# A change to a kernel

A Trainium2 kernel in raw Bass. Each change is traced through the code before it is run; then its result is given, and at the end why.

## The inputs

From the reference program:

~~~python
kernel_name = 'mk_gps_d2_gnn_r16_e6b60b'
~~~

The reference program's inputs, by name, type and shape:

~~~text
x: float32 [6250, 256]
src: int32 [100000]
dst: int32 [100000]
edge_attr_10: float32 [100000, 10]
edge_attr_4: float32 [100000, 4]
L0_gnn_W1: float32 [256, 1024]
L0_gnn_b1: float32 [1024]
L0_gnn_gamma: float32 [1024]
L0_gnn_beta: float32 [1024]
L0_gnn_W2: float32 [1024, 256]
L0_gnn_b2: float32 [256]
L0_mix_w_norm1: float32 [256]
L0_mix_w_qkv: float32 [256, 768]
L0_mix_w_out: float32 [256, 256]
L0_mix_b_out: float32 [256]
L0_mix_w_norm2: float32 [256]
L0_ffn_router_w1: float32 [256, 128]
L0_ffn_router_b1: float32 [128]
L0_ffn_router_w2: float32 [128, 6]
L0_ffn_router_b2: float32 [6]
L0_ffn_expert_w1: float32 [6, 256, 256]
L0_ffn_expert_b1: float32 [6, 256]
L0_ffn_expert_w2: float32 [6, 256, 256]
L0_ffn_expert_b2: float32 [6, 256]
L0_ffn_expert_w3: float32 [6, 256, 256]
L0_ffn_expert_b3: float32 [6, 256]
L1_gnn_w_00_0: float32 [64, 64]
L1_gnn_w_11_0: float32 [64, 64]
L1_gnn_w_01_1: float32 [64, 64]
L1_gnn_w_10_1: float32 [64, 64]
L1_gnn_fc_w1: float32 [10, 64]
L1_gnn_fc_w2: float32 [64, 1]
L1_mix_Wqkv: float32 [1536, 256]
L1_mix_Wout: float32 [256, 512]
L1_mix_bout: float32 [256]
L1_ffn_Wr: float32 [256, 8]
L1_ffn_br: float32 [8]
L1_ffn_W1: float32 [8, 256, 512]
L1_ffn_b1: float32 [8, 512]
L1_ffn_W2: float32 [8, 512, 256]
L1_ffn_b2: float32 [8, 256]
L1_ffn_gamma: float32 [256]
L1_ffn_beta: float32 [256]
~~~

## The kernel

This version passes the check below. Parts that the changes do not touch are left out, as marked.

~~~python
import math
from contextlib import ExitStack
import concourse.bass as bass
from concourse import mybir
F32 = mybir.dt.float32
I32 = mybir.dt.int32
U32 = mybir.dt.uint32
ALU = mybir.AluOpType
ACT = mybir.ActivationFunctionType
AX = mybir.AxisListType.X
ds = bass.ds
N, D, E = 6250, 256, 100000
P = 128
TN = 125
BN = 2 * TN
NB = N // BN
# ... lines 17 to 35 left out
JOB = 2 * P
# ... lines 37 to 53 left out
        self.sem, self.names, self.at = sem, names, 0
    def done(self, ins, name):
        assert self.names[self.at % len(self.names)] == name, (self.names, self.at, name)
        self.at += 1
        ins.then_inc(self.sem, 1)
    def wait(self, eng, i, name):
        value = i * len(self.names) + self.names.index(name) + 1
        if not isinstance(value, int) or value > 0:
            eng.wait_ge(self.sem, value)
# ... lines 63 to 70 left out
    def wait(self, eng, u, h):
        value = 16 * self.per * (h + 1)
        if not isinstance(value, int) or value > 0:
            eng.wait_ge(self.sems[u], value)
def pipeline(eng, n, stages, unroll=2, loop=True):
    deepest = max(lag for _, lag in stages)
    steps = n + deepest
    first = deepest + unroll
    def one(s, k=None):
        for fn, lag in stages:
            i = s - lag
            if k is not None:
                fn(k * unroll + i, i % unroll, k + i // unroll)
            elif 0 <= i < n:
                fn(i, i % unroll, i // unroll)
    turns = max(0, (n - first) // unroll)
    if turns < 2 or not loop:
        first, turns = steps, 0
    for s in range(min(first, steps)):
        one(s)
    if turns:
        with eng.Fori(0, turns) as k:
            for u in range(unroll):
                one(first + u, k)
    for s in range(first + turns * unroll, steps):
        one(s)
def gps_kernel(nc, A, out):
# ... lines 98 to 119 left out
        def sb(self, name, shape, dt=F32):
            return self.ctx.enter_context(nc.sbuf_tensor(f"{self.name}_{name}", shape, dt))
# ... lines 122 to 124 left out
        def steps(self, name, *names):
            return Steps(self.sem(name), *names)
        def landing(self, name, slots, per=1):
            return Landing([self.sem(f"{name}{u}") for u in range(slots)], per)
    def sb(name, shape, dt=F32):
        return top.enter_context(nc.sbuf_tensor(name, shape, dt))
# ... lines 131 to 138 left out
    with top:
        ps = top.enter_context(nc.psum_tensor("ps", [P, 8, 512], F32))
# ... lines 141 to 156 left out
        HC = HID // P
        store0 = layer0.enter_context(nc.sbuf_tensor("gin_hid", [P, 2 * HC * BN + HC * D], F32))
        hid = store0[:, 0:2 * HC * BN].rearrange("p (u c n) -> p u c n", u=2, c=HC)
        w2 = store0[:, 2 * HC * BN:].rearrange("p (c n) -> p c n", c=HC)
        s_w2 = sem("gin_w2")
        gin_scale = layer0.enter_context(nc.sbuf_tensor("gin_scale", [P, HC], F32))
        gin_bias = layer0.enter_context(nc.sbuf_tensor("gin_bias", [P, HC], F32))
# ... lines 164 to 187 left out
        s_held = {engine: sem(f"held_{engine}") for engine in ("DVE", "PE", "Pool")}
# ... lines 189 to 232 left out
        with p0 as ph:
# ... lines 234 to 262 left out
            with nc.Block(no_gpsimd_drain=True) as block:
# ... lines 264 to 324 left out
                def _(e):
                    for b, at in enumerate(PIECES):
                        shifted.wait(e, b, "shift")
                        for k in range(at.start, at.stop):
                            e.activation(xn[:, k, :], xin[:, k, :], ACT.Identity,
                                         bias=shift[:, k:k + 1], scale=rs[:, 0, k:k + 1]).then_inc(s_normed, 1)
# ... lines 331 to 337 left out
                    def step(ins):
                        chained(e, ins, s_v, box)
# ... lines 340 to 398 left out
        with p3f as ph:
            rows = ph.sb("rows", [TN, NT, D])
# ... lines 401 to 407 left out
            s_rows, s_hot, s_sum, s_add = (ph.sem(n) for n in ("rows", "hot", "sum", "add"))
            s_idx, s_pe, s_dve, s_chain, s_own, s_end = (ph.sem(n) for n in ("idx", "go_pe", "go_dve", "chain", "own", "end"))
            s_lft = ph.sem("lft")
            with nc.Block(no_gpsimd_drain=True) as block:
                @block.sync
                def _(e):
                    some = e.value_load(flag0[0:1, 0:1], min_val=0, max_val=E)
                    with e.If(some > 0):
                        e.wait_ge(s_lft, 3)
                        e.dma_start(left_d, lft[:, :]).then_inc(s_own, 16)
                        e.dma_start(rows[:, :, :], xn_d[0:N, :].rearrange("(t p) f -> p t f", p=TN)).then_inc(s_own, 16)
# ... lines 419 to 443 left out
                            e.sem_inc(s_held["PE"], 1)
# ... lines 445 to 452 left out
                def _(e):
                    some = e.value_load(flag0[0:1, 0:1], min_val=0, max_val=E)
                    with e.If(some > 0):
# ... lines 456 to 461 left out
                        with e.Fori(0, NTILE) as g:
                            e.memset(start[:, :], -float(TN)).then_inc(s_chain, 1)
                            with e.Fori(0, NT) as w:
# ... lines 465 to 467 left out
                                e.tensor_scalar(off[:, :], lft[:, ds(g, 1)], start[:, 0:1], None,
                                                ALU.subtract).then_inc(s_chain, 1)
# ... lines 470 to 492 left out
        def one_hot(e, to, offsets, w=WIN):
# ... lines 494 to 510 left out
        def cols(b, n=1):
            return slice((b % RB) * TN, (b % RB) * TN + n * TN)
        with g1 as ph:
# ... lines 514 to 612 left out
            s_m, s_one, s_eps = ph.sem("m"), ph.sem("one"), ph.sem("eps")
# ... lines 614 to 620 left out
            roots = ph.steps("roots", "root")
# ... lines 622 to 661 left out
            with nc.Block() as block:
                @block.sync
                def _(e):
# ... lines 665 to 677 left out
                    def load_xn(i):
                        xrs.wait(e, i - 2, "t1")
                        heavy.wait(e, i - 2, "sums")
# ... lines 681 to 705 left out
                    def load_rest(i):
                        for k, name in enumerate(("00_0", "11_0", "01_1", "10_1")):
                            for half in (LO, HI):
                                e.dma_start(parts[half, k, :], A[f"L1_gnn_w_{name}"]).then_inc(s_parts, 16)
# ... lines 710 to 718 left out
                    def load_attr(i):
# ... lines 720 to 726 left out
                        e.dma_start(w2[:, :, :], chunked(A["L0_gnn_W2"])).then_inc(s_w2, 16)
# ... lines 728 to 739 left out
                def _(e):
                    def gather(k):
                        if k % 2 == 0:
                            summed.wait(e, k // 2 - GB, "sums")
# ... lines 744 to 749 left out
                def _(e):
                    for part in counts:
                        e.activation(part, iota[0:TN, 0:1].unsqueeze(2).broadcast_to(part.shape), ACT.Copy).then_inc(s_clear, 1)
# ... lines 753 to 767 left out
                    def acts_q(i):
                        proj.wait(e, i, "q")
                        feat.wait(e, i - 1, "q")
                        bank = ps[:, 5, 0:2 * BN].rearrange("p (c n) -> p c n", c=DC)
# ... lines 772 to 780 left out
                    def square(i):
                        hsum.wait(e, i, "h")
                        roots.wait(e, i - AR, "root")
# ... lines 784 to 787 left out
                    def root(i):
# ... lines 789 to 792 left out
                        roots.done(e.activation(rr[:, i % AR, :], ss[:, i % AR, :], ACT.Sqrt,
                                                bias=eps[0:TN, 0:1], scale=1.0 / D), "root")
# ... lines 795 to 816 left out
                    def copy_emb(i):
                        eturn.wait(e, i, "turn")
                        hidden.wait(e, i - 2, "hid")
                        ecopy.done(e.activation(embT[:, i % 2, :], ps[0:UU * K1, 2, 0:P], ACT.Copy), "embT")
                    def do_silu(i):
                        hidden.wait(e, i, "hid")
# ... lines 823 to 833 left out
                def _(e):
# ... lines 835 to 838 left out
                    def blank_rows(i):
                        heavy.wait(e, NB - 1, "sums")
# ... lines 841 to 856 left out
                    def message_maps(i):
                        e.wait_ge(s_wz, 1)
                        e.wait_ge(s_parts, 8 * 16)
                        for slot, half, k, factor, m in MAPS:
                            e.tensor_scalar(wm[half, slot, m * MUL:(m + 1) * MUL], parts[half, k, :], ALPHA * factor, None, ALU.mult).then_inc(s_wm, 1)
                    def cells_of_edges():
                        turns = [0]
                        def step(ins):
                            chained(e, ins, s_split, turns)
# ... lines 866 to 906 left out
                    def join_heavy(i):
                        heavy.wait(e, i, "sums")
# ... lines 909 to 912 left out
                        joined.done(e.tensor_tensor(to, to, ps[:, 2, 0:DC * HEAVY].rearrange("p (c n) -> p c n", c=DC), ALU.add), "add")
                    def make_hot(n):
                        g, w = n + HP, WINS[n + HP]
                        summed.wait(e, n - HR, "sums")
                        ready.done(one_hot(e, hot[:, n % HR, :, 0:w], rel[:, g, :], w), "hot")
                    places = [e.alloc_register(f"g1_place{k}") for k in range(4)]
                    def accumulate(n):
# ... lines 920 to 924 left out
                        summed.wait(e, min(n | 1, NGL - 1), "sums")
# ... lines 926 to 1001 left out
                    def invert(i):
                        roots.wait(e, i, "root")
# ... lines 1004 to 1057 left out
                    def step(ins):
                        chained(e, ins, s_v, box)
# ... lines 1060 to 1070 left out
                def _(e):
# ... lines 1072 to 1089 left out
                    def sums(g):
# ... lines 1091 to 1238 left out
        class RowNorm:
# ... lines 1240 to 1255 left out
                e.sem_inc(s_held["DVE"], 1)
# ... lines 1257 to 1261 left out
            def roots(self, e, i, u):
                self.stats.wait(e, i, "pre")
                self.root.done(e.tensor_tensor(self.rs[:, u, :], self.pre[:, u, :], neg_half[0:TN, 0:self.tiles],
                                               ALU.pow), "root")
# ... lines 1266 to 1299 left out
        with p5 as ph:
# ... lines 1301 to 1310 left out
            before = ph.sb("before", [TN, TN])
# ... lines 1312 to 1353 left out
            s_ending, s_rows = ph.sem("ending"), ph.sem("rows")
# ... lines 1355 to 1358 left out
            down = ph.steps("down", "rows")
            sums1 = ph.steps("sums", "b2", "x1")
            ln = RowNorm(ph, "ln", ("f0", "f1"))
# ... lines 1362 to 1385 left out
            def pad_rows(e, at, b):
                rows = jobs_d[ds(at, JOB), :].rearrange("(t p) f -> p t f", t=2)
                e.dma_start(rows[:, :, 0:D], blank[:, :, :]).then_inc(s_pad, 16)
                e.dma_start(rows[:, :, D:RW], pad[:, b, :, :]).then_inc(s_pad, 16)
# ... lines 1390 to 1397 left out
            with nc.Block(no_gpsimd_drain=True) as block:
                @block.sync
                def _(e):
# ... lines 1401 to 1407 left out
                    for i in range(NB):
# ... lines 1409 to 1416 left out
                        if i >= 2:
                            down.wait(e, i - 2, "rows")
# ... lines 1419 to 1431 left out
                def _(e):
                    def bn_relu(half):
                        def stage(i):
                            if i >= 2:
                                h_in.wait(e, slot(i), (i - 2) // 2)
                            for c in range(HC // 2 * half, HC // 2 * (half + 1)):
                                relu.done(e.activation(hid[:, slot(i), c, :], hid[:, slot(i), c, :], ACT.Relu,
                                                       bias=gin_bias[:, c:c + 1], scale=gin_scale[:, c:c + 1]), str(c))
# ... lines 1440 to 1457 left out
                    down.wait(e, NB - 1, "rows")
# ... lines 1459 to 1469 left out
                def _(e):
                    e.wait_ge(s_w2, 16)
                    def rows(t, half):
# ... lines 1473 to 1483 left out
                    def turned(i):
                        ln.norm.wait(e, i, "f1")
                        copied.wait(e, i - 1, "cols")
# ... lines 1487 to 1492 left out
                    def router(i):
                        if i == 0:
                            e.wait_ge(s_w, 80)
                        copied.wait(e, i, "cols")
# ... lines 1497 to 1528 left out
                def _(e):
                    e.memset(before[:, :], 1.0).then_inc(s_kv, 1)
# ... lines 1531 to 1557 left out
                def _(e):
                    box = [0]
                    def step(ins):
                        chained(e, ins, s_v, box)
# ... lines 1562 to 1573 left out
                    def x1_of(i):
# ... lines 1575 to 1577 left out
                        down.wait(e, i, "rows")
# ... lines 1579 to 1587 left out
                    def f1_of(i):
                        if i == 0:
                            e.wait_ge(s_spare, 2)
                        ln.root.wait(e, i, "root")
# ... lines 1592 to 1637 left out
                    def place_rows(b, lo, hi):
                        at, n = slice(lo, hi), hi - lo
                        counted.wait(e, b, "before")
# ... lines 1641 to 1693 left out
        with p6 as ph:
# ... lines 1695 to 1701 left out
            to = ph.sb("to", [P, YB, 2], I32)
# ... lines 1703 to 1713 left out
            up = [ph.steps(n, "mm") for n in ("a", "b", "c")]
# ... lines 1715 to 1717 left out
            first = ph.steps("first", "g1", "a")
            mixed = ph.steps("mixed", "b0", "b1")
            ln = RowNorm(ph, "ln", ("s0", "v0", "s1", "v1"), bufs=NB, mv=xm_mv, rs=xm_rs)
# ... lines 1721 to 1731 left out
            def jobs_sync(e):
# ... lines 1733 to 1743 left out
                def store(m):
                    ln.norm.wait(e, m, "v1")
# ... lines 1746 to 1750 left out
            def jobs_scalar(e):
# ... lines 1752 to 1756 left out
                def relu(k, hk):
                    def stage(j, u, h):
                        up[k].wait(e, j, "mm")
                        up[k + 1].wait(e, j - 2, "mm")
                        for c in range(DC):
                            at = BSEC + k * DC + c
                            act[k].done(e.activation(hk[:, u, c, :], ps[:, 2 * k + u, c * JOB:(c + 1) * JOB],
                                                     ACT.Relu, bias=wj[:, j % WB, at:at + 1]), f"c{c}")
                    return stage
                def normed(m):
# ... lines 1767 to 1769 left out
                    for t in range(2 if m < NB - 1 else 1):
                        for name, to, x in (("s", xm[:, r, t, 0:MUL], acc[:, r, t, 0:MUL]),
                                            ("v", xm[:, r, t, MUL:D].rearrange("p (m i) -> p i m", m=3),
                                             acc[:, r, t, MUL:D].rearrange("p (i m) -> p i m", m=3))):
                            ln.norm.done(e.activation(to, x, ACT.Identity, bias=shift[:, r, t:t + 1],
                                                      scale=ln.rs[:, i, t:t + 1]), f"{name}{t}")
# ... lines 1776 to 1779 left out
                def deviation_of(m):
                    ln.stats.wait(e, m, "pre")
                    devs.done(e.activation(dev[:, ORDER5[m], :], ln.pre[:, ORDER5[m], :], ACT.Sqrt), "dev")
# ... lines 1783 to 1787 left out
                def store_ends(m):
                    ln.norm.wait(e, m, "v1")
# ... lines 1790 to 1794 left out
            def jobs_tensor(e):
# ... lines 1796 to 1827 left out
                pipeline(e, NJ, [(layer_c, 3), (layer(1, h1), 2), (layer(0, xT), 1), (turn_x, 0)], loop=False)
            def jobs_gpsimd(e):
# ... lines 1830 to 1837 left out
                def first_gate(m):
                    i, r = ORDER5[m], m % AB
                    z_in.wait(e, m % ZB, m // ZB)
                    ln.norm.wait(e, m - AB, "v1")
                    first.done(e.tensor_scalar(acc[:, r, 1, :], z[:, m % ZB, 0, 1, :],
                                               gates[:, 2 * i + 1, 0:1], None, ALU.mult), "g1")
                    first.wait(e, m, "g1")
                    gated.wait(e, m, "g0")
                    first.done(e.tensor_tensor(acc[:, r, :, :], acc[:, r, :, :],
# ... lines 1847 to 1852 left out
            def jobs_vector(e):
# ... lines 1854 to 1865 left out
                    ids.done(e.tensor_tensor(to[:, j % YB, :], goes[:, j % YB, :], xr[:, j % XB, :, D], ALU.add), "to")
                def add_b3(j, u, h):
                    up[2].wait(e, j, "mm")
                    y_out.wait(e, j % YB, j // YB - 1)
                    ysum.done(e.tensor_tensor(yj[:, j % YB, :, :], ps[:, 4 + u, :].rearrange("p (t f) -> p t f", t=2),
                                              wj[:, j % WB, 3 * WSEC:BSEC].unsqueeze(1).broadcast_to([P, 2, D]),
                                              ALU.add), "y")
                def add_first(m):
                    i, r = ORDER5[m], m % AB
                    z_in.wait(e, m % ZB, m // ZB)
                    ln.norm.wait(e, m - AB, "v1")
                    for t, name in enumerate(first.names):
                        first.done(e.scalar_tensor_tensor(acc[:, r, t, :], z[:, m % ZB, 0, t, :], gates[:, 2 * i + t, 0:1],
                                                          x1s[:, 2 * i + t, :], ALU.mult, ALU.add), name)
                def mix(m):
# ... lines 1881 to 1883 left out
                    for t in range(2):
                        first.wait(e, m, first.names[t] if m == NB - 1 else "a")
# ... lines 1886 to 1888 left out
                def stats_of(m):
                    mixed.wait(e, m, "b1")
                    ln.row_stats(e, m, ORDER5[m], acc[:, m % AB, :, :])
                def shift_of(m):
                    i = ORDER5[m]
                    devs.wait(e, m, "dev")
                    ln.root.done(e.reciprocal(ln.rs[:, i, :], dev[:, i, :]), "root")
                    ln.root.wait(e, m, "root")
                    ln.norm.wait(e, m - AB, "v1")
                    shifted.done(e.scalar_tensor_tensor(shift[:, m % AB, :], ln.mv[:, i, :, 0], -1.0, ln.rs[:, i, :],
                                                        ALU.mult, ALU.mult), "shift")
                    if m == NB - 1:
                        r = m % AB
                        m_out.wait(e, r, m // AB - 1)
                        for name, to, x in (("s1", xm[:, r, 1, 0:MUL], acc[:, r, 1, 0:MUL]),
                                            ("v1", xm[:, r, 1, MUL:D].rearrange("p (m i) -> p i m", m=3),
                                             acc[:, r, 1, MUL:D].rearrange("p (i m) -> p i m", m=3))):
                            ln.norm.done(e.tensor_scalar(to, x, ln.mv[:, i, 1, 0:1], ln.rs[:, i, 1:2],
                                                         ALU.subtract, ALU.mult), name)
# ... lines 1908 to 1919 left out
        def weighted(e, to, hot, weights, j, w=WIN):
            return e.tensor_tensor(to[:, j, 0:4 * w].rearrange("p (k w) -> p k w", k=4),
                                   hot[:, j, :].unsqueeze(1).broadcast_to([P, 4, w]),
                                   weights[:, j, :].unsqueeze(2).broadcast_to([P, 4, w]), ALU.mult)
        def edge_sums(e, bank, rows, hotw, w=WIN, at=0):
            for c in range(DC):
                n = 4 * w if c == 0 else 3 * w
                r = copies(n)
                to = ps[:, bank, at:at + r * n].rearrange("p (r n) -> p r n", r=r)
                at += r * n
                for j in range(2):
                    mm = e.matmul(to, rows[j][:, c * P:(c + 1) * P],
                                  hotw[:, j, c * w:4 * w].unsqueeze(1).broadcast_to([P, r, n]),
                                  start=(j == 0), stop=(j == 1))
            return mm
        def sums_of(bank, w=WIN, at=0):
            at = at + (copies(4 * w) - 1) * 4 * w
            return ps[:, bank, at:at + SL * w].rearrange("p (k n) -> p k n", k=SL)
        def leftover_messages(ph):
# ... lines 1939 to 1958 left out
            s_l, s_rows, s_hot, s_sum, s_add = (ph.sem(n) for n in ("l", "rows", "hot", "sum", "add"))
# ... lines 1960 to 1962 left out
            s_half = ph.sem("half")
            s_pad, s_eT, s_ec, s_hid, s_silu, s_w, s_wz = (ph.sem(n) for n in ("pad", "eT", "ec", "hid", "silu", "w", "wz"))
# ... lines 1965 to 2026 left out
                        e.sem_inc(s_held["PE"], 1)
# ... lines 2028 to 2045 left out
            def vector(e):
                some = e.value_load(flag0[0:1, 0:1], min_val=0, max_val=E)
                wt = wts[:, 0:NTILE, :].rearrange("p (g j) k -> p g j k", j=2)
                with e.If(some > 0):
# ... lines 2050 to 2052 left out
                    with e.Fori(0, NG) as g:
                        e.wait_ge(s_silu, 1)
                        e.tensor_tensor(hwr, hs, w2r[:, :].unsqueeze(1).broadcast_to([P, 2, C1]), ALU.mult).then_inc(s_w, 1)
# ... lines 2056 to 2060 left out
                        e.tensor_tensor(wr[:, :, :], wt[:, ds(g, 1), :, :].rearrange("p g j k -> p (g j) k"),
                                        rad[:, :].unsqueeze(2).broadcast_to([P, 2, 4]), ALU.mult).then_inc(s_w, 1)
                        e.wait_ge(s_w, 4)
                        e.memset(start[:, :], -float(WIN)).then_inc(s_chain, 1)
                        with e.Fori(0, NW) as w:
# ... lines 2066 to 2068 left out
                            e.tensor_scalar(off[:, :], left[:, ds(g, 1), :].rearrange("p g j -> p (g j)"),
                                            start[:, 0:1], None, ALU.subtract).then_inc(s_chain, 1)
# ... lines 2071 to 2099 left out
        XR, FR = 8, 4
        x_out = Landing([sem(f"xo{u}") for u in range(XR)])
        f_out, t_out = (Landing([sem(f"{n}{u}") for u in range(FR)]) for n in ("fo", "to"))
        def second_gather(ph):
# ... lines 2104 to 2119 left out
            half = ph.sb("half", [P, 22 * D])
            wkv = half[:, 0:8 * D].rearrange("p (c n) -> p c n", c=DC)
            kT = half[:, 8 * D:8 * D + 4 * TN].rearrange("p (u c n) -> p u c n", u=2, c=DC)
            sq = half[0:TN, 10 * D:14 * D].rearrange("p (h d) -> p h d", d=HD1)
            v1 = half[0:TN, 14 * D:18 * D].rearrange("p (u n) -> p u n", u=2)
            k1 = half[0:TN, 18 * D:22 * D].rearrange("p (u n) -> p u n", u=2)
# ... lines 2126 to 2138 left out
            xmT = half[:, 0:XI * D].rearrange("p (u f) -> p u f", u=XI)[:, :, 0:DC * TN].rearrange("p u (c n) -> p u c n", c=DC)
            x2 = half[0:TN, XI * D:2 * XI * D].rearrange("p (u f) -> p u f", u=XI)
            xb = half[0:TN, 2 * XI * D:(2 * XI + XB) * D].rearrange("p (u f) -> p u f", u=XB)
            x3 = half[0:TN, (2 * XI + XB) * D:(2 * XI + XB + XR) * D].rearrange("p (u f) -> p u f", u=XR)
# ... lines 2143 to 2152 left out
            hidden = ph.steps("hidden", "hid")
# ... lines 2154 to 2157 left out
            summed = ph.steps("summed", "sums")
# ... lines 2159 to 2173 left out
            rows = ph.steps("rows", "rows")
            biased = ph.steps("biased", "xb")
            sums3 = ph.steps("sums", "s", "x3")
            ln = RowNorm(ph, "ln", ("f",), tiles=1, bufs=XR)
# ... lines 2178 to 2216 left out
            with nc.Block(no_gpsimd_drain=True) as block:
                @block.sync
                def _(e):
# ... lines 2220 to 2247 left out
                    def load(i):
# ... lines 2249 to 2252 left out
                        rows.wait(e, i - XI, "rows")
# ... lines 2254 to 2261 left out
                    def store_f3(i):
                        ln.norm.wait(e, i, "f")
# ... lines 2264 to 2270 left out
                def _(e):
# ... lines 2272 to 2274 left out
                    def gather(g):
                        summed.wait(e, g - GB, "sums")
# ... lines 2277 to 2285 left out
                def _(e):
# ... lines 2287 to 2289 left out
                    def zero(b):
                        rows.wait(e, b - RB, "rows")
                        to = ring[:, :, cols(b)]
                        pads = [ring[:, :, RING1:RING1 + WIN]] if b % RB == 0 else []
                        for part in (*pads, to):
                            ins = e.activation(part, iota[:, 0:1].unsqueeze(2).broadcast_to([P, SL, part.shape[2]]), ACT.Copy)
                        blank.done(ins, "zero")
                    def square(i):
                        sizes.wait(e, i - 1, "sum")
                        dots.wait(e, i - 2, "dots")
                        for q, bank, to, name, copy in ((0, KB, k1, "k", "raw"), (H1, V, v1, "v", "copy")):
                            proj.wait(e, i, name)
                            squares.done(e.activation(sq[:, q:q + H1, :].rearrange("p h d -> p (h d)"), ps[0:TN, bank, :],
                                                      ACT.Square), name)
                            squares.done(e.activation(to[:, i % 2, :], ps[0:TN, bank, :], ACT.Copy), copy)
                    def roots(i):
                        sizes.wait(e, i, "prod")
                        kn.wait(e, i - 2, "k")
                        kroot.done(e.activation(rs[:, i % 2, :], pr[:, i % 2, :], ACT.Sqrt), "root")
                    def deviations(i):
                        ln.stats.wait(e, 2 * i + 1, "pre")
                        ln.norm.wait(e, 2 * i + 1 - XR, "f")
                        at = slice(2 * i % XR, 2 * i % XR + 2)
                        spread_of.done(e.activation(ln.rs[:, at, 0], ln.pre[:, at, 0], ACT.Sqrt), "dev")
# ... lines 2314 to 2319 left out
                    def weigh(g):
# ... lines 2321 to 2323 left out
                        summed.wait(e, g - HR, "sums")
# ... lines 2325 to 2329 left out
                    def copy_emb(i):
                        eturn.wait(e, i, "turn")
                        hidden.wait(e, i - 2, "hid")
                        ecopy.done(e.activation(embT[:, i % 2, :], ps[0:UU * K1, 2, 0:P], ACT.Copy), "embT")
                    def do_silu(i):
                        hidden.wait(e, i, "hid")
# ... lines 2336 to 2339 left out
                    timeline(LAST_STEP, (GROUPS, [(weigh, 3)]), (RAD, [(do_silu, 7), (copy_emb, 3)]), (ZERO, [(zero, 0)]),
                             (KV, [(square, 8), (roots, 11)]), (PAIRS, [(deviations, 10)]), (F3, [(copy, 5)]))
                @block.vector
                def _(e):
# ... lines 2344 to 2347 left out
                    def mask(i):
                        e.memset(same[:, :], 0.0).then_inc(s_z, 1)
                        e.wait_ge(s_z, 1)
                        for q in range(2):
                            qs = slice(q * HD1, (q + 1) * HD1)
                            e.memset(same[qs, qs], 1.0 / N).then_inc(s_z, 1)
                    def centre(i):
# ... lines 2355 to 2358 left out
                        e.scalar_tensor_tensor(heads, means[:, :].unsqueeze(2).broadcast_to([P, DC * 2 * H1, HD1]),
                                               -1.0 / HD1, heads, ALU.mult, ALU.add).then_inc(s_p, 1)
                    def make_hot(g):
                        if g == 0:
                            e.wait_ge(s_in, 32)
                        summed.wait(e, g - HR, "sums")
# ... lines 2365 to 2371 left out
                    def radial(i):
# ... lines 2373 to 2378 left out
                        rads.done(e.tensor_tensor(hwr[:, :, :], hs[:, i % 2, :, :],
                                                  w2r[:, :].unsqueeze(1).broadcast_to([P, UU, C1]), ALU.mult), "mul")
# ... lines 2381 to 2385 left out
                    def scale_weights(i):
# ... lines 2387 to 2390 left out
                        scaled.done(e.tensor_tensor(wr[:, n % 2, 0:k, :], wts[:, n * P:n * P + k, :],
                                                    ps[:, 2, 0:k].unsqueeze(2).broadcast_to([P, k, 4]), ALU.mult), "wr")
                    places = [e.alloc_register(f"g2_place{k}") for k in range(4)]
                    def accumulate(g):
# ... lines 2395 to 2398 left out
                        summed.wait(e, last_of(g), "sums")
# ... lines 2400 to 2405 left out
                        added.done(e.tensor_tensor(to, to, sums_of(bank_of(g)[0], w, bank_of(g)[1]), ALU.add), "add")
# ... lines 2407 to 2425 left out
                    def scale_k(i):
# ... lines 2427 to 2432 left out
                        kn.done(e.tensor_tensor(heads, heads,
                                                rs[:, u, :].unsqueeze(2).broadcast_to([TN, H1, HD1]), ALU.mult), "k")
                    def mix_masked(i):
                        e.wait_ge(s_z, 3)
                        dots.wait(e, NT - 1, "dots")
                        e.tensor_tensor(acc[:, :, :], ps[:, DOTS, :].rearrange("p (j d) -> p j d", j=IC),
                                        same[:, :].unsqueeze(1).broadcast_to([P, IC, P]), ALU.mult).then_inc(s_f, 1)
# ... lines 2440 to 2460 left out
                    def x3_of(i):
                        r = i % XR
                        rows.wait(e, i, "rows")
# ... lines 2464 to 2470 left out
                        ln.row_stats(e, i, r, x3[:, r:r + 1, :])
                    def f3_of(i):
                        if i % 2 == 0:
                            at = slice(i % XR, i % XR + 2)
                            spread_of.wait(e, i // 2, "dev")
                            ln.root.done(e.reciprocal(ln.rs[:, at, 0], ln.rs[:, at, 0]), "root")
                        ln.root.wait(e, i // 2, "root")
                        turn.wait(e, i - FR, "turn")
                        f_out.wait(e, i % FR, i // FR - 1)
                        ln.norm.done(ln.scaled(e, i % XR, 0, f3[:, i % FR, :], x3[:, i % XR, :]), "f")
# ... lines 2481 to 2486 left out
                def _(e):
# ... lines 2488 to 2490 left out
                    def sums(g):
# ... lines 2492 to 2495 left out
                        summed.done(edge_sums(e, bank_of(g)[0], [got[:, 2 * (g % GB) + j, :] for j in range(2)],
                                              hotw[:, g % HR, :, :], WINS[g], bank_of(g)[1]), "sums")
# ... lines 2498 to 2508 left out
                    def hidden_of(i):
# ... lines 2510 to 2513 left out
                        hidden.done(e.matmul(ps[:, 7, 0:UU * C1], embT[:, i % 2, :],
                                             w1b[:, :, :].rearrange("p u c -> p (u c)"), start=True, stop=True), "hid")
# ... lines 2516 to 2521 left out
                    def project(i):
# ... lines 2523 to 2525 left out
                        for bank, name, at in ((KB, "k", 0), (V, "v", INNER)):
                            squares.wait(e, i - 1, "raw" if name == "k" else "copy")
                            for c in range(DC):
                                mm = e.matmul(ps[0:TN, bank, :], kT[:, i % 2, c, :], wkv[:, c, at:at + INNER],
                                              start=(c == 0), stop=(c == DC - 1))
                            proj.done(mm, name)
                    def products(i):
                        kn.wait(e, i, "k")
                        squares.wait(e, i, "copy")
                        for j in range(IC):
                            js = slice(j * P, (j + 1) * P)
# ... lines 2537 to 2553 left out
                    def product(i):
# ... lines 2555 to 2564 left out
                        for k in range(SL):
                            mm = e.matmul(to[:, FILLED[k]], ring[:, k, cols(i)], wm[:, k, FILLED[k]], start=False, stop=(k == SL - 1))
                        rows.done(mm, "rows")
                    def turned(i):
                        ln.norm.wait(e, i, "f")
# ... lines 2570 to 2576 left out
                    timeline(LAST_STEP, (GROUPS, [(sums, LEAD)]), (RAD, [(hidden_of, 5), (turn_emb, 1)]), (CHUNKS, [(turn_radial, 11)]),
# ... lines 2578 to 2583 left out
        with p11 as ph:
            FC = F1 // P
            w1 = ph.sb("w1", [P, 2, DC, F1])
            w2 = ph.sb("w2", [P, 2, FC, D])
            b1 = ph.sb("b1", [P, 2, FC])
            bias = ph.sb("bias", [TN, D])
# ... lines 2590 to 2594 left out
            s_in, s_b1, s_w2, s_sc, s_v, s_e, s_pe, s_sel = (
                ph.sem(n) for n in ("in", "b1", "w2", "sc", "v", "e", "pe", "sel"))
            s_w1 = [ph.sem(f"w1_{k}") for k in range(3)]
            W1_PARTS = [(0, slice(0, F1 // 2)), (0, slice(F1 // 2, F1)), (1, slice(0, F1))]
            flat = wts[:, :, :].rearrange("p r k -> p (r k)")
            mean = flat[:, 0:DC]
            lg, ex, rw, rank = (flat[0:1, DC + k * NE1:DC + (k + 1) * NE1] for k in range(4))
            at = DC + 4 * NE1
            keys, rest = (flat[0:1, at + k * NE1:at + (k + 1) * NE1] for k in range(2))
            best = flat[0:1, at + 3 * NE1:at + 3 * NE1 + 2].rearrange("p (k a) -> p k a", k=2)
            first = flat[0:1, at + 3 * NE1 + 2:at + 3 * NE1 + 4].rearrange("p (k a) -> p k a", k=2)
            one = flat[0:1, at + 3 * NE1 + 4:at + 3 * NE1 + 5]
            gate = flat[0:1, at + 3 * NE1 + 6:at + 3 * NE1 + 8]
# ... lines 2608 to 2613 stand in the diff
            y = ph.sb("y", [TN, 2, 2, D])
            c_in, f_in, x_in, y_out = (ph.landing(n, 2) for n in ("ci", "fi", "xi", "yo"))
# ... lines 2616 to 2625 stand in the diff
                    for landing, n in ((x_out, XR), (f_out, FR), (t_out, FR)):
                        for u in range(n):
                            landing.wait(e, u, (NT - 1 - u) // n)
                    def load_columns(i, u, h):
                        up.wait(e, i - 2, BANKS[-1])
                        c_in.start(e.dma_start(f3T[:, u, :, :], f3T_d[ds(i * 2, 2), :, :].rearrange("t p n -> p t n")), u)
                    def load_rows(i, u, h):
                        sums.wait(e, i - 2, "bias")
                        f_in.start(e.dma_start(f3[:, u, :, :], rows_of(f3_d, i)), u)
                        fin.wait(e, i - 2, "beta")
# ... lines 2636 to 2652 left out
                    for k in range(2):
                        e.dma_start(w2[:, k, :, :], A["L1_ffn_W2"][ds(x[k], 1), :, :]
# ... lines 2655 to 2659 left out
                    def later(load):
                        return lambda i, u, h: None if isinstance(i, int) and i < 2 else load(i, u, h)
                    pipeline(e, NB, [(later(load_columns), 0), (store, 2), (later(load_rows), 0)])
# ... lines 2663 to 2665 left out
                def _(e):
# ... lines 2667 to 2674 left out
                    def layer_up(i, u, h):
                        c_in.wait(e, u, h)
                        for q in range(FC):
                            act.wait(e, i - 1, BANKS[q])
                            for m in range(2):
                                k, f = divmod(2 * q + m, FC)
                                for done, (x, at) in zip(s_w1, W1_PARTS):
                                    if isinstance(i, int) and i == 0 and (k, f * P) == (x, at.start):
                                        e.wait_ge(done, 16)
                                for c in range(DC):
                                    mm = e.matmul(ps[:, q, m * BN:(m + 1) * BN], w1[:, k, c, f * P:(f + 1) * P],
                                                  f3T[:, u, :, c * TN:(c + 1) * TN],
                                                  start=(c == 0), stop=(c == DC - 1))
                            up.done(mm, BANKS[q])
                    def layer_down(i, u, h):
                        if isinstance(i, int) and i == 0:
                            e.wait_ge(s_pe, 5)
                            for k in range(2):
# ... lines 2693 to 2708 stand in the diff
                        e.wait_ge(s_e, 2 * k + 1)
                        e.activation(ex[:, :], lg[:, :], ACT.Exp, scale=-1.0, bias=one[:, 0:1]).then_inc(s_e, 1)
                    e.wait_ge(s_e, 5)
                    e.activation(gate[:, 1:2], one[:, :], ACT.Exp).then_inc(s_e, 1)
# ... lines 2713 to 2719 stand in the diff
                                k, f = divmod(2 * q + m, FC)
                                ins = e.activation(hid[:, u, k, f, :], ps[:, q, m * BN:(m + 1) * BN], ACT.Gelu,
                                                   bias=b1[:, k, f:f + 1])
                            act.done(ins, BANKS[q])
# ... lines 2724 to 2730 stand in the diff
                    def step(ins):
                        chained(e, ins, s_v, box)
                    def softmax(k):
                        step(e.tensor_reduce(one[:, :], lg[:, :], AX, ALU.min))
                        e.sem_inc(s_e, 1)
                        e.wait_ge(s_e, 2 * k + 2)
                        step(e.tensor_reduce(one[:, :], ex[:, :], AX, ALU.add))
                        step(e.reciprocal(one[:, :], one[:, :]))
                        step(e.tensor_scalar(rw[:, :], ex[:, :], one[:, 0:1], None, ALU.mult))
# ... lines 2740 to 2744 left out
                    step(e.scalar_tensor_tensor(lg[:, :], ps[0:1, 6, 0:NE1], -1.0 / N, br[:, :], ALU.mult, ALU.subtract))
# ... lines 2746 to 2751 left out
                    for k, x in enumerate((rw, rest)):
                        step(e.tensor_reduce(best[:, k, :], x[:, :], AX, ALU.max))
                        step(e.scalar_tensor_tensor(keys[:, :], x[:, :], best[:, k, 0:1], rank[:, :], ALU.is_equal, ALU.mult))
                        step(e.tensor_reduce(first[:, k, :], keys[:, :], AX, ALU.max))
                        if k == 0:
                            step(e.scalar_tensor_tensor(rest[:, :], rank[:, :], first[:, 0, 0:1], rw[:, :], ALU.not_equal, ALU.mult))
                    step(e.tensor_scalar(chosen[:, :], first[:, :, 0], -1.0, 8.0, ALU.mult, ALU.add))
                    e.sem_inc(s_sel, 1)
                    step(e.tensor_tensor(one[:, :], best[:, 1, :], best[:, 0, :], ALU.subtract))
                    e.sem_inc(s_e, 1)
                    e.wait_ge(s_e, 6)
                    step(e.tensor_scalar(one[:, :], gate[:, 1:2], 1.0, None, ALU.add))
                    step(e.reciprocal(gate[:, 0:1], one[:, :]))
                    step(e.tensor_tensor(gate[:, 1:2], gate[:, 1:2], gate[:, 0:1], ALU.mult))
                    e.sem_inc(s_pe, 1)
                    e.wait_ge(s_pe, 4)
                    step(e.tensor_copy(gates[:, :], ps[:, 7, 0:2]))
                    e.wait_ge(s_w2, 4 * 16)
                    for k in range(2):
                        step(e.tensor_scalar(b2[:, k, :], b2[:, k, :], gate[:, k:k + 1], None, ALU.mult))
# ... lines 2772 to 2777 stand in the diff
                    e.wait_ge(s_in, 2 * 16)
                    def both(x):
                        return x[:, :].unsqueeze(1).broadcast_to([TN, 2, D])
                    def residual(i, u, h):
                        x_in.wait(e, u, h)
                        y_out.wait(e, u, h - 1)
                        fin.done(e.tensor_tensor(y[:, u, :, :], x3[:, u, :, :], both(beta), ALU.add), "beta")
# ... lines 2785 to 2794 stand in the diff
                        ln.root.wait(e, i, "root")
                        for t in range(2):
                            ln.norm.done(ln.scaled(e, u, t, z[:, u, t, :], z[:, u, t, :]), f"n{t}")
                        ln.norm.wait(e, i, "n1")
                        fin.done(e.tensor_tensor(z[:, u, :, :], z[:, u, :, :], both(gamma), ALU.mult), "gamma")
                        fin.wait(e, i, "gamma")
                        fin.done(e.tensor_tensor(y[:, u, :, :], y[:, u, :, :], z[:, u, :, :], ALU.add), "out")
                    pipeline(e, NB, [(finish, 1), (residual, 0)])
_ORDER = [*range(MUL), *(MUL + 3 * i + m for m in range(3) for i in range(MUL))]
# ... lines 2804 to 2826 left out
~~~

## The check

Each version is built for the chip and then run in the instruction-level simulator with its race detector on. The run must end, and the outputs must be finite and agree with the reference within bounds. A version can fail by a data race, a semaphore race, a deadlock, NaN or inf, wrong values, a read of memory that it has not written, or a refusal by the build. The simulator fills memory that was never written with NaN and refuses most reads of bytes that still belong to an earlier tile.

## Change 1, to the kernel above

~~~diff
--- before.py
+++ after.py
@@ -2608,6 +2608,8 @@
             chosen = ph.sb("chosen", [1, 2], I32)
             f3T = ph.sb("f3T", [P, 2, 2, DC * TN])
             hid = ph.sb("hid", [P, 2, 2, FC, BN])
+            halves = ph.sb("halves", [P, 4, FC, P])
+            mixes = ph.sb("mixes", [P, 2, 4, FC, TN])
             f3 = ph.sb("f3", [TN, 2, 2, D])
             x3 = ph.sb("x3", [TN, 2, 2, D])
             z = ph.sb("z", [TN, 2, 2, D])
@@ -2616,10 +2618,17 @@
             BANKS = [f"{q}" for q in range(FC)]
             up = ph.steps("up", *BANKS)
             act = ph.steps("act", *BANKS)
-            down = ph.steps("down", "rows")
-            sums = ph.steps("sums", "bias", "z")
+            combined = ph.steps("combined", "late", "drop", "odd", "even")
+            down = ph.steps("down", "one", "six", "seven", "five", "rest")
+            sums = ph.steps("sums", "bias", "one", "six", "seven", "five", "z")
             ln = RowNorm(ph, "ln", ("n0", "n1"))
             fin = ph.steps("fin", "beta", "gamma", "out")
+            def pairs_of(u):
+                return hid[:, u, :, :, :].rearrange("p k (g m) n -> p (k g) m n", m=2)
+            def corner(u, t, m):
+                return pairs_of(u)[:, :, m, t * TN:(t + 1) * TN]
+            def weights_of(m, half):
+                return w2[:, :, :, half * P:(half + 1) * P].rearrange("p k (g m) n -> p (k g) m n", m=2)[:, :, m, :]
             with nc.Block(no_gpsimd_drain=True) as block:
                 @block.sync
                 def _(e):
@@ -2693,16 +2702,25 @@
                                 mm = e.matmul(ps[0:TN, 6, 0:D], ones[0:1, 0:TN], b2[:, k, :], start=(k == 0), stop=(k == 1))
                             mm.then_inc(s_pe, 1)
                             e.wait_ge(s_sc, 1)
+                        if isinstance(i, int) and i == 1:
+                            sums.wait(e, 0, "bias")
                         sums.wait(e, i - 2, "z")
-                        for t in range(2):
-                            for j in range(2 * FC):
-                                k, f = divmod(j, FC)
-                                if t == 0 and j % 2 == 0:
-                                    act.wait(e, i, BANKS[j // 2])
-                                mm = e.matmul(ps[0:TN, 4 + u, t * D:(t + 1) * D], hid[:, u, k, f, t * TN:(t + 1) * TN],
-                                              w2[:, k, f, :], start=(j == 0), stop=(j == 2 * FC - 1))
-                        down.done(mm, "rows")
-                    pipeline(e, NB, [(layer_down, 1), (layer_up, 0)])
+                        combined.wait(e, i, "even")
+                        late, drop, odd, even = (mixes[:, u, k, :, :] for k in range(4))
+                        terms = (("one", 4, 0, corner(u, 0, 0), weights_of(0, 0)),
+                                 ("six", 4, 1, odd, halves[:, 1, :, :]),
+                                 ("seven", 4, 2, drop, halves[:, 2, :, :]),
+                                 ("five", 4, 3, late, halves[:, 0, :, :]),
+                                 ("two", 5, 0, corner(u, 0, 1), weights_of(1, 0)),
+                                 ("three", 5, 1, even, weights_of(1, 1)),
+                                 ("rest", 5, 2, corner(u, 1, 1), halves[:, 3, :, :]))
+                        for name, bank, at, rows, cols in terms:
+                            for q in range(FC):
+                                mm = e.matmul(ps[0:TN, bank + 2 * u, at * P:(at + 1) * P], rows[:, q, :], cols[:, q, :],
+                                              start=(q == 0), stop=(q == FC - 1))
+                            if name in down.names:
+                                down.done(mm, name)
+                    pipeline(e, NB, [(layer_up, 0), (layer_down, 1)])
                 @block.scalar
                 def _(e):
                     for k in range(2):
@@ -2713,7 +2731,7 @@
                     def gelu(i, u, h):
                         if isinstance(i, int) and i == 0:
                             e.wait_ge(s_b1, 2 * 16)
-                        down.wait(e, i - 2, "rows")
+                        down.wait(e, i - 2, "rest")
                         for q in range(FC):
                             up.wait(e, i, BANKS[q])
                             for m in range(2):
@@ -2724,7 +2742,17 @@
                     pipeline(e, NB, [(gelu, 0)])
                 @block.gpsimd
                 def _(e):
-                    pipeline(e, NB, [(lambda i, u, h: ln.roots(e, i, u), 0)])
+                    def combine(i, u, h):
+                        act.wait(e, i, BANKS[-1])
+                        down.wait(e, i - 2, "rest")
+                        late, drop, odd, even = (mixes[:, u, k, :, :] for k in range(4))
+                        combined.done(e.tensor_tensor(late, corner(u, 1, 0), corner(u, 1, 1), ALU.add), "late")
+                        combined.done(e.tensor_tensor(drop, corner(u, 0, 0), corner(u, 1, 0), ALU.subtract), "drop")
+                        combined.wait(e, i, "late")
+                        combined.done(e.tensor_tensor(odd, late, corner(u, 0, 0), ALU.subtract), "odd")
+                        combined.wait(e, i, "odd")
+                        combined.done(e.tensor_tensor(even, corner(u, 0, 1), odd, ALU.subtract), "even")
+                    pipeline(e, NB, [(combine, 0), (lambda i, u, h: ln.roots(e, i, u), 1)])
                 @block.vector
                 def _(e):
                     box = [0]
@@ -2772,6 +2800,10 @@
                     e.sem_inc(s_pe, 1)
                     for k in range(2):
                         step(e.tensor_scalar(w2[:, k, :, :], w2[:, k, :, :], gates[:, k:k + 1], None, ALU.mult))
+                    step(e.tensor_tensor(halves[:, 0, :, :], weights_of(0, 1), weights_of(0, 0), ALU.subtract))
+                    step(e.tensor_tensor(halves[:, 2, :, :], weights_of(1, 1), weights_of(0, 1), ALU.subtract))
+                    step(e.tensor_tensor(halves[:, 1, :, :], weights_of(1, 1), halves[:, 0, :, :], ALU.subtract))
+                    step(e.tensor_tensor(halves[:, 3, :, :], weights_of(1, 0), halves[:, 1, :, :], ALU.subtract))
                     e.sem_inc(s_sc, 1)
                     e.wait_ge(s_pe, 6)
                     step(e.tensor_copy(bias[:, :], ps[0:TN, 6, 0:D]))
@@ -2785,10 +2817,20 @@
                         f_in.wait(e, u, h)
                         ln.norm.wait(e, i - 2, "n1")
                         sums.done(e.tensor_tensor(z[:, u, :, :], f3[:, u, :, :], both(bias), ALU.add), "bias")
-                        down.wait(e, i, "rows")
-                        sums.wait(e, i, "bias")
-                        sums.done(e.tensor_tensor(z[:, u, :, :], ps[0:TN, 4 + u, :].rearrange("p (t f) -> p t f", t=2),
-                                                  z[:, u, :, :], ALU.add), "z")
+                        quarters = z[:, u, :, :].rearrange("p t (h n) -> p (t h) n", h=2)
+                        before = "bias"
+                        for k, (name, to) in enumerate((("one", slice(0, 4)), ("six", slice(1, 4)),
+                                                        ("seven", slice(2, 4)), ("five", slice(1, 4, 2)))):
+                            down.wait(e, i, name)
+                            sums.wait(e, i, before)
+                            n = (4, 3, 2, 2)[k]
+                            term = ps[0:TN, 4 + 2 * u, k * P:(k + 1) * P].unsqueeze(1).broadcast_to([TN, n, P])
+                            sums.done(e.tensor_tensor(quarters[:, to, :], term, quarters[:, to, :], ALU.add), name)
+                            before = name
+                        down.wait(e, i, "rest")
+                        sums.wait(e, i, "five")
+                        sums.done(e.tensor_tensor(quarters[:, 0:3, :], ps[0:TN, 5 + 2 * u, 0:3 * P].rearrange("p (q n) -> p q n", q=3),
+                                                  quarters[:, 0:3, :], ALU.add), "z")
                         sums.wait(e, i, "z")
                         ln.row_stats(e, i, u, z[:, u, :, :])
                     def finish(i, u, h):
~~~

### Trace

1. The hunks, in order.
 - Buffers: new `halves` [P,4,FC,P] and `mixes` [P,2,4,FC,TN].
 - Steps: new `combined`; `down` goes from one name to five and `sums` from two to six. Helpers `corner` and `weights_of` are added.
 - Tensor queue: `layer_down` becomes seven products in banks 4+2u and 5+2u, with a new wait at i == 1; the pipeline runs `layer_up` first.
 - Scalar: the `gelu` wait is renamed to "rest".
 - GpSimd: `combine` is added, and `ln.roots` moves to lag 1.
 - Vector: four weight combinations come before `s_sc`, and five adds into z replace one.

2. Constants. `layer_up` uses banks q in range(FC) and the old `layer_down` used banks 4 and 5, which fits FC = 4 and F1 = 512. `halves` takes 4·4·128·4 = 8192 B per partition and `mixes` 2·4·4·125·4 = 16000 B. The phase's other large buffers are w1 8192, w2 8192, hid 16000, f3T 4000 and four of 4096. Persistent tensors lie in omitted lines, so the total cannot be formed. Nothing printed shows an overflow.

3. Are the views right? `hid[:, u]` is [P,2,4,250]. Splitting f into (g m) with m = 2 gives k step 4·250 and g step 2·250, so (k g) merges into four entries with step 500. `corner` is [P,4,125]. `weights_of` merges alike, with step 2·256, into [P,4,128]. Both sides index j = 2q+m, so the contraction chunks agree.

4. Is the algebra right? Write A(t,m) and B(m,h).
 - late = A10+A11, odd = late−A00, even = A01−odd, drop = A00−A10.
 - halves0 = B01−B00, halves1 = B11−halves0, halves2 = B11−B01, halves3 = B10−halves1.
 - This is the seven-product Winograd form. C00 = one+two; C01 = one+six+five+three; C10 = one+six+seven+rest, with the sign carried by halves3; C11 = one+six+seven+five.
 - The slices 0:4, 1:4, 2:4 and 1:4:2, then 0:3 from bank 5+2u, put each term where it belongs. The values are correct.

5. Step names. `combined` is marked late, drop, odd, even. `down` is marked one, six, seven, five, rest, since two and three are not in `down.names`. `sums` is marked bias, one, six, seven, five, z. The assertion in `done` holds for all three. Waiting for "even" at i = 0 means value 4, so all four increments, drop included, must have arrived.

6. Could the new PE order deadlock? At s = 0 the queue runs `layer_up(0)`; at s = 1 `layer_up(1)`, `layer_down(0)`; at s = 2 `layer_up(2)`, `layer_down(1)`.
 - `layer_up(2)` needs act(1), and gelu(1) waits on nothing in `down`. gelu(2) needs down(0) "rest", which is already ahead on PE.
 - On GpSimd, `combine(s)` precedes `roots(s-1)`. `combine(s)` needs act(s), and through it columns s, while the store at sync step s needs only roots(s-2), hence combine(s-1).
 - Columns s-1 are loaded at step s-1, before that store. With NB = 25, PE peels s = 0..2, loops 11 turns of two and ends at s = 25, where `layer_down(24)` runs alone. No cycle appears.

7. Is slot reuse covered? `combine(i)` writes mixes slot u after `down.wait(e, i - 2, "rest")`, by which point all seven products of i-2 have finished. gelu(i) overwrites hid under the same wait, and "rest" comes after "even", so GpSimd's reads of that slot are over. PE reads `corner(u, 0, 0)` directly, after act(i) through `combined`. Within `combine`, the waits on "late" and "odd" close the GpSimd dependences.

8. Banks 6 and 7 are newly taken by u = 1. Bank 6 holds the bias product, and `tensor_copy(bias...)` reads it before the "bias" add of i = 0. The i == 1 branch, peeled at s = 2 with an integer i, has `sums.wait(e, 0, "bias")`. Bank 7 is read by the copy into `gates`, earlier on the same Vector chain. The body of `chained` is omitted; the later position of "bias" on that chain supports the order.

9. Operands. `combine` on GpSimd reads only hid and mixes, both SBUF. Each of the five Vector adds that replace the one has one PSUM input (`term` in the first four) and one SBUF input. Each matmul output is 128 fp32 columns inside one bank. Each group's start=True clears bank bits, but earlier groups in the bank are already closed, so their data stays.

10. Who uses bank 4 while the early products are drained? For i = 0, "one", "six", "seven" and "five" go to bank 4 at columns 0, 128, 256 and 384, partitions 0..124. After the fourth "one" matmul, `down.done(mm, name)` raises `down` to 1. The loop goes straight to the four "six" matmuls in the same bank, with no wait between.
 - Vector, released by `down.wait(e, i, name)` at value 1 and by "bias", reads `ps[0:TN, 4 + 2 * u, k * P:(k + 1) * P]` with k = 0, that is bank 4.
 - Does any line keep "six" from writing during that read? The waits in `layer_down`, `sums.wait(e, i - 2, "z")` and `combined.wait` among them, all stand before "one". Nothing closes it.

11. Do disjoint columns excuse this? The Trainium skill's PSUM page says that a TensorE write and a VectorE read in one bank and one 32-partition quadrant collide even at disjoint columns, that the hardware does not arbitrate, and that readers get wrong data. The guard must therefore be by bank. Here all four quadrants are shared.
 - The earlier code keeps to that: `accumulate` waits for `last_of(g)` or `n | 1`, and the removed layer_down marked "rows" only after the whole bank.

12. Is it merely a rare schedule? The same opening occurs for "six" against "seven" and for "seven" against "five", in bank 4 for even i and bank 6 for odd i, in all 25 trips. Once bias is ready ahead of PE, Vector's read of "one" starts just as "six" begins to stream. Even in a trip where Vector lags, no semaphore orders the pair. Bank 5+2u is free of this: it is read only after "rest", its last product.

13. Weighing. Arithmetic, step names, slots and queue order hold, and no deadlock shows. The fault met first is the unordered Tensor write and Vector read of one PSUM bank within `layer_down`, expected at the first block. The race detector should report it as a bank conflict.

Verdict before the run: it fails with a data race (chance of passing: 10 in 100).

### Result

The version failed with a data race.

~~~text
PsumBankConflict: PSUM bank conflict (core 0): DVE READ(ps) and the earlier PE WRITE(ps) both use PSUM bank 4, partitions 0-31, and nothing orders them: the earlier instruction is PE instruction #7048 and engine DVE is only synchronized with PE instructions through #7036.
Prior Instruction I-48903 :  PE Matmult out=[dt.float32@ps_set+2432:[[4096, 125], [1, 128]]] in=[dt.float32@p11_halves_set+384:[[2048, 128], [1, 128]], dt.float32@p11_mixes_set+375:[[4000, 128], [1, 125]]] start_tensor_calc=False stop_tensor_calc=True tile_size=(128, 128) tile_position=(0, 0)  update:S[p11_down]++1
Current Instruction I-49459 : DVE TensorTensor wait:S[p11_sums]>=1 out=[dt.float32@p11_z_set:[[1024, 125], [1, 512]]] in=[dt.float32@ps_set+2048:[[4096, 125], [0, 4], [1, 128]], dt.float32@p11_z_set:[[1024, 125], [1, 512]]] op=AluOpType.add  update:S[p11_sums]++1
~~~

## Trying a fix

Step 10 found this. DVE reads `ps_set+2048`, the "one" quarter, synchronized only through PE #7036; PE #7048, twelve matmuls later, is the last "five" product at `ps_set+2432` in bank 4. Each Vector read must wait for "five", the bank's last write.

~~~diff
--- before.py
+++ after.py
@@ -2822,5 +2822,5 @@
                         for k, (name, to) in enumerate((("one", slice(0, 4)), ("six", slice(1, 4)),
                                                         ("seven", slice(2, 4)), ("five", slice(1, 4, 2)))):
-                            down.wait(e, i, name)
+                            down.wait(e, i, "five")
                             sums.wait(e, i, before)
                             n = (4, 3, 2, 2)[k]
~~~

"five" ends the writes to bank 4+2u; the next block in that bank waits for "z" of i-2, after all its reads. Bank 5+2u is already read only after "rest". PE needs nothing from these adds to reach "five", so no cycle arises, and the repeated wait keeps every step name and count. The remaining risk is a later fault in the looped blocks or the bank 6 and 7 handover, which the `i == 1` wait seems to cover. Chance of passing: 88 in 100.

The patched version passed the check.

The run confirms that the wait cures the conflict in the simulator; the patched version was not run on a chip. One wait for "five" before the "one" add would do, as the other adds follow it through `sums.wait(e, i, before)`, so the three repeats add nothing. Given up is the overlap of the "one", "six" and "seven" adds with the rest of bank 4 + 2u's products. No other printed place needs mending.

## Why change 1 failed

The rule, from the Trainium skill's PSUM page and enforced by the check, is that two engines must be ordered per bank and quadrant, whatever the columns. A chip would be harmed: that page gives a `PSUM_COLLISION` error and wrong data for colliding readers when the accesses overlap. Before the change, `down.done(mm, "rows")` came after all the matmuls of the block, so no write to the bank was left when Vector read it.

The trace in hindsight. Steps 10 and 11 decided it, and they hold. Step 10 illustrated with "six"; the message names the last "five" matmul, which the same missing order leaves open.

Recounted: 16000 B for `mixes`, 8192 B for `halves`, 11 turns after three peeled steps, and 25 trips all agree. The patched version's pass settles the doubts on space, algebra, the PE order and the added Pool work as far as the simulator goes. Step 8 leaned on `chained`, whose body is left out, and step 2 could not total the space.

To carry over. When a product group's completion signal is split into finer ones, check that no later matmul writes the same PSUM bank and quadrant while another engine, released by the earlier signal, reads it, even at other columns.
